# A change to a kernel

A Trainium2 kernel in raw Bass. Each change is traced through the code before it is run; then its result is given, and at the end why.

## The inputs

From the reference program:

~~~python
kernel_name = 'mk_flamingo_gated_d2_seqx_r2_d0c4ad'
~~~

The reference program's inputs, by name, type and shape:

~~~text
x: float32 [4, 1024, 1024]
ctx_2048: float32 [4, 1024, 1024]
g_xattn: float32 [2]
g_ffn: float32 [2]
L0_ffn_weight: float32 [1024, 1024]
L0_ffn_norm_weight: float32 [1024]
L1_ffn_router_w: float32 [1024, 8]
L1_ffn_Wa: float32 [8, 1024, 128]
L1_ffn_Wb: float32 [8, 128, 1024]
~~~

## The kernel

This version passes the check below. Parts that the changes do not touch are left out, as marked.

~~~python
from contextlib import ExitStack
import concourse.bass as bass
from concourse import mybir
P = 128
B, S, D = 4, 1024, 1024
TILES = B * S // P
PER_BATCH = S // P
KB = D // P
HALF = 512
E, RANK = 8, 128
HEAD_ROWS = 128
FP8_MAX, ACT_EPS, W_EPS = 448.0, 1e-4, 1e-6
# ... lines 13 to 20 left out
ROUND_FP8 = 1.5 * 2.0 ** 20
STEP_FP8 = 2.0 ** 20
FP8_MIN_NORMAL = 2.0 ** -6
EXP_MASK = 0x7F80
SPLIT7 = 2.0 ** 17 + 1.0
TINY = 1e-17
F32, F16, BF16 = mybir.dt.float32, mybir.dt.float16, mybir.dt.bfloat16
U32, U16 = mybir.dt.uint32, mybir.dt.uint16
ALU = mybir.AluOpType
ACT = mybir.ActivationFunctionType
AX = mybir.AxisListType
ds = bass.ds
FIRST, LAST = -10, TILES + 1
C_ABS, C_ROUND, C_FILL, C_MAX = 10, 9, 8, 19
PREP = 24
X_RING, C_RING = 7, 12
GROUPS, GROUP_ROWS, CHUNK = 16, 64, 8
HALF_CHUNK = CHUNK // 2
TABLE_STEPS = tuple(PER_BATCH * b - C_ABS for b in range(1, B))
C_GROUPS = ((0, 4), (4, 2), (6, 2), (8, 3), (11, 1))
# ... lines 41 to 47 stand in the diff
        self.sem, self.per = sem, per
    def at(self, tile, k=None, shift=0):
        return tile * self.per + (self.per * shift + (self.per if k is None else k))
def flamingo_two_layers(nc, x, ctx_in, g_xattn, g_ffn, w0, gamma, router_w, wa, wb, out):
    x_rows = x.rearrange("b s d -> (b s) d")
    c_rows = ctx_in.rearrange("b s d -> (b s) d")
    c_columns = ctx_in.rearrange("b (s r) (k q) -> b k s r q", s=GROUPS, k=KB)
    c_sets = ctx_in.rearrange("b (s r) (k q) -> b r s k q", s=GROUPS, k=KB)
    o_rows = out.rearrange("b s d -> (b s) d")
    x1_rows = nc.dram_tensor("x1_scratch", (B * S, D), F32, kind="Internal").ap()
    def rows(t, tile):
        return t[ds(tile * P, P), :]
    with ExitStack() as stack:
        def sb(name, shape, dt=F32):
            return stack.enter_context(nc.sbuf_tensor(name, shape, dt))
        def signal(name, per=1):
            return Signal(stack.enter_context(nc.semaphore(name)), per)
        def signals(name, n, per=1):
            return [signal(f"{name}{i}", per) for i in range(n)]
        tern = sb("tern", [P, KB, D], F16)
        wa_both = sb("wa_both", [P, 2, KB, D], F16)
        wa_hi, wa_lo = wa_both[:, 0], wa_both[:, 1]
        wb_hi, wb_lo = sb("wb_hi", [P, E, D], F16), sb("wb_lo", [P, E, D], F16)
        probs = sb("probs", [P, 2 * KB * D], F16)
        arena = [None, None] + [sb(f"arena{i}", [P, KB * D], F16) for i in range(2, 4)]
        slot = [sb(f"slot{i}", [P, D]) for i in range(14)]
# ... lines 74 to 76 left out
        neg_half, neg_one = sb("neg_half", [P, TILES]), sb("neg_one", [P, 1])
        half_pow = sb("half_pow", [P, 2])
        head_tab = sb("head_tab", [P, TILES, 3])
        row_tab = sb("row_tab", [P, TILES, 2])
        row_ab = sb("row_ab", [P, TILES])
        def lo_hi(t):
            v = t.bitcast(F16) if isinstance(t, bass.AP) else t[:].bitcast(F16)
            return v[:, 0:D], v[:, D:2 * D]
        tiny, used = sb("tiny", [P, 512]), [0]
        def small(n=1):
            used[0] += n
            return tiny[:, used[0] - n:used[0]]
        def quarters(ap):
            return ap.rearrange("p (a n) -> p a n", n=D)
        a2, a3 = quarters(arena[2][:].bitcast(F32)), quarters(arena[3][:].bitcast(F32))
        XP = [a2[:, i] for i in range(4)] + [a3[:, i] for i in range(3)]
        XS = a3[:, 3]
        XSTEP, CSTEP = [[t.bitcast(BF16)[:, i * D:(i + 1) * D] for i in range(2)] for t in (XS, slot[3][:])]
        XC = [slot[i] for i in range(3)]
        GSQ = slot[10]
        XQ = lo_hi(slot[5])
# ... lines 98 to 104 stand in the diff
        wide = slot[13][:, 384:HALF]
        W0T = slot[13][:, HALF:D].bitcast(F16)
# ... lines 107 to 118 stand in the diff
        apart = [small(2 * KB).rearrange("p (k two) -> p k two", two=2)[:, :, 0] for i in range(5)]
        xam, xrec, xsafe, xk = apart[0], apart[1], apart[2], apart[3:5]
        xt2 = small(KB)
        xdh, xdl = (slot[13][:, 192 + i * 32:224 + i * 32].rearrange("p (a k) -> p a k", a=4) for i in range(2))
        BK = PER_BATCH * KB
        own_block, csafe = slot[13][:, HALF:HALF + BK], slot[13][:, HALF + BK:HALF + 2 * BK]
        cjunk = slot[13][:, HALF + 2 * BK:HALF + 3 * BK]
        cam = slot[13][:, HALF + 3 * BK:HALF + 3 * BK + 2 * PER_BATCH].rearrange("p (b i) -> p b i", b=2)
        diag = slot[13][:, D - 2 * P:D].bitcast(F16).rearrange("p (b n) -> p b n", b=2)
        cham, crh, cbm, crb = small(PER_BATCH), small(PER_BATCH), small(), small()
        cmx, cown, crec, crk, cstep = small(), small(), small(), small(2), small(2)
        cdq, ct2, cdh, cdl = small(), small(), small(), small()
        ecol = small(B)
        wst, wfin = small(3 * KB), small(4)
        wsum, wmax = small(), small()
        wsc, winv, wam, winvs, wamp, wab, ocol, rcol = (
            small(), small(), small(3), small(3), small(3), small(),
            small(), small())
        ea, ec, eden, erec = (small(TILES) for i in range(4))
        esum = small(2)
        gmax, gone, groot, gsc, ginv, gq, wgate, c2col = (small() for i in range(8))
        X2, KX, T3, T4 = (slot[0], slot[1], slot[2]), slot[3], slot[5], slot[6]
        Y = T3
        Q2, Q2T = lo_hi(slot[7])
        QHL = (lo_hi(slot[8]), lo_hi(slot[9]))
        K2, V2 = ([arena[2][:, (4 * i + 2 * par) * D:(4 * i + 2 * par + 2) * D] for par in range(2)] for i in range(2))
        P2, T42 = [slot[i][:].bitcast(F16) for i in (12, 13)], slot[10][:].bitcast(F16)
        MT, HT = slot[11][:].bitcast(F16), slot[4][:].bitcast(F16)
# ... lines 147 to 149 left out
        KHL, VHL = [halves(k) for k in K2], [halves(v) for v in V2]
# ... lines 151 to 169 left out
        g_turn, g_spread = accs[0:1, 0, 0:P], accs[:, 1, 0:1]
        def blocks(ap):
            return ap.rearrange("p (k n) -> p k n", k=ap.shape[1] // P)
        def spread(ap, n=P):
            return ap.unsqueeze(2).to_broadcast([P, ap.shape[1], n])
        const_in, ids, gates, rw_in = signal("const_in", 16), signal("ids"), signal("gates"), signal("rw_in", 16)
        gsq, blocked = signal("gsq"), signal("blocked")
        c0_in, c_in = signals("c0_in", len(C_GROUPS), 16 * KB), signals("c_in", C_RING, 16 * CHUNK)
        ca_max, cf_wide, cf_spread = signal("ca_max"), signal("cf_wide", 2), signal("cf_spread")
        cf_d, cf_k, cf_diag, cf_tab = signal("cf_d", 12), signal("cf_k", 2), signal("cf_diag", 2), signal("cf_tab", 4)
        c_a, c_s, c_u, c_q = (signal(f"c_{n}") for n in ("a", "s", "u", "q"))
        c_fill, c_out = signal("c_fill", 2), signal("c_out", 2)
        x_in, x_st, x_rs, x_xc = (signals("x_in", 2, 16), signal("x_st", 4), signal("x_rs"),
                                        signal("x_xc"))
        x_am, x_k, x_v, x_s, x_u, x_q = (signal("x_am", 3), signal("x_k"), signal("x_v"), signal("x_s", 2), signal("x_u"),
                                         signal("x_q"))
        x_d, x_hi, x_lo, x_turned = signal("x_d", 3), signal("x_hi"), signal("x_lo"), signals("x_turned", 2, 32)
        mm1, e_x1, x1_out, e_st, e_sq, e_max = (signal("mm1"), signal("e_x1"), signal("x1_out", 16), signal("e_st"),
                                                signal("e_sq"), signal("e_max"))
        st_in, st_red = signals("st_in", 2, 16), signal("st_red")
# ... lines 190 to 198 stand in the diff
        l3_st, l3_p, l3_t, l3_hi, l3_lo = (signal("l3_st", 3), signal("l3_p", 3), signal("l3_t"), signal("l3_hi"),
                                           signal("l3_lo"))
        kx_in, k_hi, k_lo, k_turned = signal("kx_in", 16), signal("k_hi"), signal("k_lo"), signal("k_turned", 16)
        s_sc, s_mx, s_nb, s_exp, s_ri = (signal("s_sc", 8), signal("s_mx", 8), signal("s_nb", 8),
                                         signal("s_exp", 8), signal("s_ri", 16))
        s_ph, s_pl, s_pv, s_x3 = signal("s_ph", 8), signal("s_pl", 8), signal("s_pv", 2), signal("s_x3", 2)
        s_pt = signal("s_pt0", 16 * KB // 2), signal("s_pt1", 16 * KB // 2)
        l4_st, l4_p, l4_n, l4_t, l4_hi, l4_lo = (signal("l4_st", 3), signal("l4_p", 3), signal("l4_n", 4),
                                                 signal("l4_t"), signal("l4_hi"), signal("l4_lo"))
        m_turned, r_mm, r_d, r_exp, r_comb = (signal("m_turned", 16), signal("r_mm"), signal("r_d", 11),
                                              signal("r_exp"), signal("r_comb", 2))
        h_mm, h_s, h_hi, h_lo, h_turned = (signal("h_mm", 2), signal("h_s", 2), signal("h_hi", 2), signal("h_lo", 2),
                                           signal("h_turned", 16))
        h_part = signals("h_part", 2, 32)
        o_mm, o_x4, o_out = signal("o_mm", 2), signal("o_x4", 2), signal("o_out", 16)
        block = stack.enter_context(nc.Block())
        def weight_tile(kind, r):
            if kind == 0:
                return w0[ds(r * P, P), :]
            if kind == 1:
                return wa[:, ds(r * P, P), :].rearrange("e k r -> k e r")
            return wb[ds(r, 1), :, :].rearrange("e r n -> (e r) n")
        def weight_slot(t, kind):
            return t.rearrange("p (e r) -> p e r", e=E) if kind == 1 else t
        def after(eng, sig, tile, k=None):
            if tile >= 0:
                eng.wait_ge(sig.sem, sig.at(tile, k))
        def is_x(n):
            return 0 <= n < TILES
        def maxima_of(j):
            return [m for m in range(PER_BATCH, TILES) if j == (m - C_MAX + 1 if m < 2 * PER_BATCH else m - C_MAX)]
        def stats_of(j):
            return [t for t in range(2 * KB) if t * STAT_STEPS // (2 * KB) == j]
        def is_c(m, start=0):
            return start <= m < TILES
# ... lines 234 to 237 left out
        def load_c_columns(eng, m, count, k, sig):
            b, i = divmod(m, PER_BATCH)
            at = m % C_RING
            if at == C_RING - 1:
                ring, first = slot[4][:], 0
            else:
                ring, first = (tern, wb_hi, wb_lo)[at // 4][:].rearrange("p e n -> p (e n)").bitcast(F32), at % 4
# ... lines 245 to 257 left out
        def _(sp):
            def load_c(m):
# ... lines 260 to 262 left out
                after(sp, c_q, m + count - 1 - C_RING)
# ... lines 264 to 269 left out
            for n in range(X_EARLY):
                sp.dma_start(XP[n], rows(x_rows, n)).then_inc(x_in[n].sem, 16)
# ... lines 272 to 277 left out
            sp.dma_start(rw_raw, router_w.rearrange("(k p) e -> p k e", p=P)).then_inc(rw_in.sem, 16)
            def load_x(n):
                after(sp, x_xc, n - 2)
                if n >= X_RING:
                    sp.wait_ge(x1_out.sem, x1_out.at(n - X_RING))
                    sp.wait_ge(e_sq.sem, e_sq.at(n - X_RING))
                sp.dma_start(XP[n % X_RING], rows(x_rows, n)).then_inc(x_in[n % 2].sem, 16)
            def load_stat(t):
                kind, r = divmod(t, KB)
                after(sp, st_red, t - 2)
                sp.dma_start(weight_slot(WST[t % 2][:], kind + 1), weight_tile(kind + 1, r)).then_inc(st_in[t % 2].sem, 16)
            def load_sum(t):
                if t == 0:
                    sp.wait_ge(gsq.sem, 1)
                after(sp, s0_red, t - 1)
                if t < KB:
                    sp.dma_start(gamma_b[:], weight_tile(0, t)).then_inc(s0_in.sem, 16)
                else:
                    sp.dma_start(gamma_b[:], gamma.partition_broadcast(P)).then_inc(gamma_in.sem, 16)
            def load_prep(r):
# ... lines 298 to 311 stand in the diff
                after(sp, mm1, n - 2)
                for i in range(2):
                    sp.dma_start_transpose(blocks(XT[n % 2][i]), XHL[n % 2][i]).then_inc(x_turned[n % 2].sem, 16)
            def turn_w0(r):
                sp.wait_ge(w_tern.sem, w_tern.at(r))
                sp.dma_start_transpose(tern[:, :, r * P:(r + 1) * P], W0T).then_inc(w_turned.sem, 16)
            def store_x1(n):
                sp.wait_ge(e_x1.sem, e_x1.at(n))
                sp.dma_start(rows(x1_rows, n), XP[n % X_RING]).then_inc(x1_out.sem, 16)
            load_x(2)
            load_x(3)
            for n in range(X_EARLY):
                turn_x(n)
            for j in range(FIRST, LAST + 1):
                if is_x(j + 5) and j + 5 > 3:
                    load_x(j + 5)
                if is_c(j + C_MAX + 1, C_RING):
                    load_c(j + C_MAX + 1)
                for t in stats_of(j + 1):
                    load_stat(t)
                if is_x(j + 1) and j + 1 >= X_EARLY:
# ... lines 333 to 350 stand in the diff
                after(sp, k_lo, n - 1)
                sp.dma_start(KX[:], rows(c_rows, n)).then_inc(kx_in.sem, 16)
            def load_x1(n):
                if n >= 3:
                    sp.wait_ge(s_x3.sem, s_x3.at(n - 3))
                sp.dma_start(X2[n % 3][:], rows(x1_rows, n)).then_inc(xa_in[n % 3].sem, 16)
            def store_last(h):
                cols = slice(h * HALF, (h + 1) * HALF)
                sp.wait_ge(o_x4.sem, o_x4.at(TILES - 1, h + 1))
                sp.dma_start(rows(o_rows, TILES - 1)[:, cols], X3[(TILES - 1) % 2][:, cols]).then_inc(o_out.sem, 16)
            def turn_hidden_half(n, h):
                sp.wait_ge(h_hi.sem, h_hi.at(n, h + 1))
                sp.wait_ge(h_lo.sem, h_lo.at(n, h + 1))
                after(sp, o_mm, n - 1)
                for part in range(2):
                    first = part * KB + h * KB // 2
                    sp.dma_start_transpose(blocks(HT)[:, first:first + KB // 2], T42[:, first * P:(first + KB // 2) * P])\
                      .then_inc(h_part[h].sem, 16)
            def store_out(n):
                sp.wait_ge(o_x4.sem, o_x4.at(n))
                sp.dma_start(rows(o_rows, n), X3[n % 2]).then_inc(o_out.sem, 16)
# ... lines 372 to 397 left out
            for n in range(-2, TILES + 2):
# ... lines 399 to 415 left out
                if before and n - 2 < TILES - 1:
# ... lines 417 to 426 left out
            for h in range(2):
                turn_hidden_half(TILES - 1, h)
            for h in range(2):
                store_last(h)
            sp.wait_ge(o_out.sem, o_out.at(TILES))
        @block.gpsimd
        def _(pool):
# ... lines 434 to 447 left out
            def x_low(n):
                pool.wait_ge(x_q.sem, x_q.at(n))
# ... lines 450 to 454 left out
            def x_round(n):
# ... lines 456 to 458 left out
                pool.tensor_tensor(XQ[n % 2], XC[n % 3][:], XSTEP[n % 2], ALU.subtract).then_inc(x_q.sem, 1)
            def c_round(m):
                pool.wait_ge(c_u.sem, c_u.at(m))
                after(pool, c_fill, m - 2)
                pool.tensor_tensor(CQ[m % 2], C[m % C_RING], CSTEP[m % 2], ALU.subtract).then_inc(c_q.sem, 1)
# ... lines 464 to 476 left out
            def row_norms(k, first, count):
                cols = slice(first, first + count)
                pool.wait_ge(e_sq.sem, e_sq.at(first + count - 1))
# ... lines 480 to 486 left out
            def weight_factors():
                pool.wait_ge(wf_dve.sem, 10)
                pool.tensor_scalar(wamp[:], winvs[:], AMP, 1.0, ALU.mult, ALU.mult).then_inc(wf_pool.sem, 1)
# ... lines 490 to 501 left out
            for j in range(FIRST, LAST + 1):
# ... lines 503 to 514 left out
                if j == PREP - 1:
                    weight_factors()
                if j == PREP - 4:
                    weight_roots()
                if j == TILES - 1:
                    row_norms(0, 0, TILES - 2)
            row_norms(1, TILES - 2, 2)
# ... lines 522 to 530 left out
            def query_low(n):
                pool.wait_ge(l3_hi.sem, l3_hi.at(n))
                pool.tensor_tensor(QHL[n % 2][1], T3[:], QHL[n % 2][0], ALU.subtract).then_inc(l3_lo.sem, 1)
            def hidden_low(n, h):
                half = slice(h * HALF, (h + 1) * HALF)
                pool.wait_ge(h_hi.sem, h_hi.at(n, h + 1))
                pool.tensor_tensor(T4HL[1][:, half], T4[:, half], T4HL[0][:, half], ALU.subtract).then_inc(h_lo.sem, 1)
# ... lines 538 to 551 left out
            for n in range(-1, TILES + 1):
# ... lines 553 to 580 left out
        def _(act):
            def by_block(dst, src, factors, sig):
                for k in range(KB):
                    a = act.activation(dst[:, k * P:(k + 1) * P], src[:, k * P:(k + 1) * P], ACT.Identity,
                                       scale=factors[:, k:k + 1])
                a.then_inc(sig.sem, 1)
            def centre(n):
# ... lines 588 to 590 left out
                after(act, x_q, n - 3)
                act.activation(XC[n % 3][:], XP[n % X_RING], ACT.Identity, bias=xmv[:, i, 0:1], scale=-1.0)\
# ... lines 593 to 596 left out
            def x_high(n):
                act.wait_ge(x_q.sem, x_q.at(n))
# ... lines 599 to 601 left out
                by_block(XHL[n % 2][0], XQ[n % 2], xdh[:, n % 4], x_hi)
            def c_abs(m):
                b, i = divmod(m, PER_BATCH)
                if i == 0:
                    act.wait_ge(cf_k.sem, cf_k.at(b))
                after(act, c_q, m - 2)
                act.activation(CSTEP[m % 2], C[m % C_RING], ACT.Abs, scale=cstep[:, b % 2:b % 2 + 1]).then_inc(c_a.sem, 1)
            def c_evict(m, half):
                b, i = divmod(m, PER_BATCH)
                act.wait_ge(c_fill.sem, c_fill.at(m, half + 1))
                if i == 0:
                    after(act, mm1, (b - 1) * PER_BATCH - 1)
                r = i * CHUNK + half * HALF_CHUNK
                act.activation(w_out[b % 2][:, :, :, r:r + HALF_CHUNK], filled, ACT.Identity, scale=1.0 / FILL)\
                   .then_inc(c_out.sem, 1)
            def x1_square(n):
                act.wait_ge(e_st.sem, e_st.at(n))
                after(act, e_max, n - 1)
                act.activation(SQ, XP[n % X_RING], ACT.Square, bias=row_tab[:, n, 0:1],
# ... lines 621 to 631 stand in the diff
                   .then_inc(st_red.sem, 1)
            for n in range(X_EARLY):
                centre(n)
            for n in range(X_EARLY):
                x_scale(n)
            for n in range(X_EARLY):
                x_high(n)
            for j in range(FIRST, LAST + 1):
                if j == -5:
                    act.wait_ge(const_in.sem, 48)
                    act.activation(gate[:], gate_in[:], ACT.Tanh).then_inc(gates.sem, 1)
                    act.activation(GSQ[:], gamma_b[:], ACT.Square).then_inc(gsq.sem, 1)
                if j == PREP:
                    act.wait_ge(wf_pool.sem, 5)
                    act.wait_ge(mm1.sem, mm1.at(PREP - 1))
                    act.wait_ge(c_q.sem, c_q.at(TILES - 1))
                if j < 0 and is_c(j + C_ABS):
                    c_abs(j + C_ABS)
                if is_x(j + 1) and j + 1 >= X_EARLY:
                    x_high(j + 1)
                if is_x(j + 2) and j + 2 >= X_EARLY:
                    x_scale(j + 2)
                if is_c(j + C_FILL):
                    c_evict(j + C_FILL, 0)
                if is_x(j + 4) and j + 4 >= X_EARLY:
                    centre(j + 4)
                if is_c(j + C_FILL):
                    c_evict(j + C_FILL, 1)
                for t in stats_of(j):
                    weight_stat(t)
                if j >= 0 and is_c(j + C_ABS):
# ... lines 663 to 668 stand in the diff
            def key_high(n):
                act.wait_ge(kx_in.sem, kx_in.at(n))
                act.activation(KHL[n % 2][0], KX[:], ACT.Identity, scale=head_tab[:, n, 0:1]).then_inc(k_hi.sem, 1)
            def exp(n, c):
                act.wait_ge(s_mx.sem, s_mx.at(n, c + 1))
                act.activation(nbias[c % 2][:], nmx[c % 2][:], ACT.Identity, scale=head_tab[:, n, 1:2]).then_inc(s_nb.sem, 1)
                act.wait_ge(s_nb.sem, s_nb.at(n, c + 1))
                if c >= 2:
                    act.wait_ge(s_pl.sem, s_pl.at(n, c - 1))
                else:
                    after(act, s_pl, n - 1, KB - 1 + c)
                act.activation(PF[c % 2], sc[:, c % 2, :], ACT.Exp, bias=nbias[c % 2][:], scale=head_tab[:, n, 1:2],
                               accum_out=rsum[c % 2][:]).then_inc(s_exp.sem, 1)
            def prob_high(n, c):
                act.wait_ge(s_ri.sem, s_ri.at(n, 2 * c + 2))
                chunks = s_pt[c % 2]
                if n > 0 or c >= 2:
                    act.wait_ge(chunks.sem, chunks.at(n, 16 * (c // 2)))
                act.activation(PH[c % 2], PF[c % 2], ACT.Identity, scale=rinv[c % 2][:]).then_inc(s_ph.sem, 1)
            def query_full(n):
                act.wait_ge(l3_p.sem, l3_p.at(n))
                after(act, s2_y, n)
                act.activation(T3[:], X2[n % 3][:], ACT.Identity, bias=nb3[:], scale=rs3[:]).then_inc(l3_t.sem, 1)
# ... lines 692 to 695 left out
            def rows_full(n):
                act.wait_ge(l4_p.sem, l4_p.at(n))
                act.activation(T4[:], X3[n % 2], ACT.Identity, bias=nb4[:], scale=rs4[:]).then_inc(l4_t.sem, 1)
# ... lines 699 to 710 left out
            for n in range(-1, TILES + 1):
# ... lines 712 to 752 left out
        def _(pe):
# ... lines 754 to 758 left out
            def fill(m, half):
                b, i = divmod(m, PER_BATCH)
                if half == 0:
                    pe.wait_ge(c_q.sem, c_q.at(m))
# ... lines 763 to 767 left out
                    if m - C_FILL == PREP - 2:
                        pe.wait_ge(wf_dve.sem, 6)
                    if m - C_FILL == PREP - 1:
# ... lines 771 to 777 left out
                mm.then_inc(c_fill.sem, 1)
            def product(j, ks):
                w = j // PER_BATCH % 2
                hi, lo = XT[j % 2]
                for k in ks:
                    cols = slice(k * P, (k + 1) * P)
                    for lhs, rhs, start, stop in ((hi, w_hi[w], k == 0, False), (hi, w_lo[w], False, False),
# ... lines 785 to 790 left out
            for j in range(FIRST, TILES):
# ... lines 792 to 805 left out
                if j == PREP - 3:
# ... lines 807 to 810 left out
                if j == PREP - 2:
# ... lines 812 to 869 left out
            def router(n):
                pe.wait_ge(m_turned.sem, m_turned.at(n))
                after(pe, s2_x2, min(n + 2, TILES - 1))
# ... lines 873 to 878 left out
            def hidden(n, h, ks):
# ... lines 880 to 884 left out
                mm = three_pass_half((ACC_H0, ACC_H1)[h], h, MTHL[0], MTHL[1], wa_hi, wa_lo, ks)
                if ks[-1] == KB - 1:
                    mm.then_inc(h_mm.sem, 1)
            def output(n, h, ks):
                if ks[0] == 0:
# ... lines 890 to 892 left out
                    else:
                        after(pe, s2_x2, min(n + 3, TILES - 1))
                mm = three_pass_half((ACC_O0, ACC_O1)[h], h, HTHL[0], HTHL[1], wb_hi, wb_lo, ks)
                if ks[-1] == KB - 1:
                    mm.then_inc(o_mm.sem, 1)
            def output_last(h, ks):
                mm = three_pass_half((ACC_H0, ACC_O1)[h], h, HTHL[0], HTHL[1], wb_hi, wb_lo, ks)
                if ks[-1] == KB - 1:
                    mm.then_inc(o_mm.sem, 1)
            every, early, late = range(KB), range(KB // 2), range(KB // 2, KB)
            for n in range(-1, TILES + 1):
# ... lines 904 to 916 left out
                if before:
                    output(n - 2, 0, late)
# ... lines 919 to 931 left out
                if prev:
                    hidden(n - 1, 1, late)
# ... lines 934 to 937 left out
            pe.wait_ge(h_s.sem, h_s.at(TILES - 1, 1))
            output_last(0, early)
            pe.wait_ge(o_x4.sem, o_x4.at(TILES - 2))
            output_last(1, early)
            pe.wait_ge(h_part[1].sem, h_part[1].at(0))
            output_last(0, late)
            output_last(1, late)
        @block.vector
        def _(dve):
# ... lines 947 to 953 left out
            def x_mask(n):
                dve.wait_ge(x_v.sem, x_v.at(n))
                after(dve, x_q, n - 2)
                dve.tensor_scalar(XSTEP[n % 2].bitcast(U16), XC[n % 3][:].bitcast(U16)[:, 1::2], EXP_MASK, None,
                                  ALU.bitwise_and).then_inc(x_s.sem, 1)
            def x_step(n):
                s = XSTEP[n % 2]
                dve.wait_ge(x_s.sem, x_s.at(n, 1))
                dve.tensor_scalar(s, s, FP8_MIN_NORMAL, ROUND_FP8, ALU.max, ALU.mult).then_inc(x_s.sem, 1)
            def x_add(n):
                v = XC[n % 3][:]
                dve.wait_ge(x_s.sem, x_s.at(n))
                dve.tensor_tensor(v, v, XSTEP[n % 2], ALU.add).then_inc(x_u.sem, 1)
# ... lines 967 to 977 left out
            def x_stats(n):
# ... lines 979 to 981 left out
                row_stats(XP[n % X_RING], xst, xmv[:, i], x_st, n)
# ... lines 983 to 1003 left out
            def x_split(n, part):
                d, hi, lo = xsafe, xdh[:, n % 4], xdl[:, n % 4]
                if part == 0:
                    dve.scalar_tensor_tensor(out=xt2[:], in0=d, scalar=SPLIT7, in1=d, op0=ALU.mult,
                                             op1=ALU.subtract).then_inc(x_d.sem, 1)
                if part == 1:
                    dve.wait_ge(x_d.sem, x_d.at(n, 1))
                    dve.scalar_tensor_tensor(out=hi, in0=d, scalar=SPLIT7, in1=xt2[:], op0=ALU.mult,
                                             op1=ALU.subtract).then_inc(x_d.sem, 1)
                if part == 2:
                    dve.wait_ge(x_d.sem, x_d.at(n, 2))
                    dve.tensor_tensor(lo, d, hi, ALU.subtract).then_inc(x_d.sem, 1)
# ... lines 1016 to 1026 left out
            def c_factors(b):
# ... lines 1028 to 1035 left out
                dve.tensor_tensor_reduce(out=cjunk, in0=csafe, in1=own_block, scale=1.0, scalar=0.0, op0=ALU.mult,
# ... lines 1037 to 1050 left out
                dve.scalar_tensor_tensor(out=ct2[:], in0=cdq[:], scalar=SPLIT7, in1=cdq[:], op0=ALU.mult,
                                         op1=ALU.subtract).then_inc(cf_d.sem, 1)
                dve.wait_ge(cf_d.sem, cf_d.at(b, 10))
                dve.scalar_tensor_tensor(out=cdh[:], in0=cdq[:], scalar=SPLIT7, in1=ct2[:], op0=ALU.mult,
                                         op1=ALU.subtract).then_inc(cf_d.sem, 1)
                dve.wait_ge(cf_d.sem, cf_d.at(b, 11))
                dve.tensor_tensor(cdl[:], cdq[:], cdh[:], ALU.subtract).then_inc(cf_d.sem, 1)
                dve.wait_ge(cf_d.sem, cf_d.at(b, 12))
                turned = ident.rearrange("p (s k) -> p k s", k=KB)
                after(dve, c_fill, (b - 1) * PER_BATCH - 1)
                for part, col in enumerate((cdh, cdl)):
                    dve.tensor_scalar(diag[:, i, part * P:(part + 1) * P].rearrange("p (k s) -> p k s", k=KB), turned,
                                      col[:], FILL, ALU.mult, ALU.mult).then_inc(cf_diag.sem, 1)
                dve.wait_ge(cf_diag.sem, cf_diag.at(b))
            def finish_x1(n):
# ... lines 1066 to 1069 left out
                dve.scalar_tensor_tensor(out=XP[n % X_RING], in0=sc[:, n % 2, :], scalar=ecol[:, b:b + 1], in1=XP[n % X_RING],
# ... lines 1071 to 1073 left out
            def x1_max(n):
                dve.wait_ge(e_sq.sem, e_sq.at(n))
                dve.tensor_tensor_reduce(out=SQ, in0=SQ, in1=GSQ[:], scale=1.0, scalar=0.0, op0=ALU.mult,
# ... lines 1077 to 1096 left out
                dve.wait_ge(wf_dve.sem, 7)
                dve.tensor_scalar(wide[0:1, :], ones[0:1, :], wsum[0:1, :], None, ALU.mult).then_inc(wf_dve.sem, 1)
            def weight_factors():
                dve.wait_ge(wf_pe.sem, 2)
                dve.tensor_scalar(wsc[:], w_spread[:, 0:1], 1.0 / (D * D), SCALE_EPS, ALU.mult, ALU.max)
                dve.tensor_scalar(wam[:], w_spread[:, 1:4], TINY, None, ALU.max).then_inc(wf_dve.sem, 1)
                dve.wait_ge(wf_dve.sem, 9)
                dve.reciprocal(winv[:], wsc[:])
                dve.reciprocal(winvs[:], wam[:]).then_inc(wf_dve.sem, 1)
            def router_split():
                dve.wait_ge(wf_pool.sem, 5)
                dve.tensor_scalar(rw_hl[:, :, 0:E], rw_raw, wamp[:, 2:3], None, ALU.mult).then_inc(wf_dve.sem, 1)
                dve.wait_ge(wf_dve.sem, 11)
                dve.scalar_tensor_tensor(out=rw_hl[:, :, E:2 * E], in0=rw_raw, scalar=wamp[:, 2:3],
                                         in1=rw_hl[:, :, 0:E], op0=ALU.mult, op1=ALU.subtract).then_inc(wf_dve.sem, 1)
            def ternary_round(r):
                dve.wait_ge(w_n.sem, w_n.at(r))
                w = raw(0, r)
                dve.tensor_scalar(w, w, 1.0, -1.0, ALU.min, ALU.max).then_inc(w_clip.sem, 1)
                dve.wait_ge(w_clip.sem, w_clip.at(r))
# ... lines 1117 to 1126 stand in the diff
            for n in range(X_EARLY):
                x_stats(n)
            for n in range(X_EARLY):
                x_max(n)
                x_safe(n)
                x_recip(n)
                x_factor(n)
                for part in range(3):
                    x_split(n, part)
            for n in range(X_EARLY):
                x_mask(n)
                x_step(n)
                x_add(n)
            for m in range(PER_BATCH):
                c_max(m)
            dve.wait_ge(blocked.sem, 1)
            c_widest(0)
            c_factors(0)
            for j in range(FIRST, LAST + 1):
                next_x = is_x(j + 2) and j + 2 >= X_EARLY
                if j in TABLE_STEPS:
                    c_factors((j + C_ABS) // PER_BATCH)
                if j == PREP - 2:
                    weight_widest()
                if j == PREP - 1:
                    weight_factors()
                if j == PREP:
                    router_split()
                if next_x:
                    x_safe(j + 2)
                if is_c(j + C_ROUND):
                    c_step(j + C_ROUND)
                if next_x:
                    x_recip(j + 2)
                    x_split(j + 2, 0)
                    x_factor(j + 2)
                    x_split(j + 2, 1)
                if is_c(j + C_ROUND):
                    c_add(j + C_ROUND)
                if next_x:
                    x_split(j + 2, 2)
# ... lines 1168 to 1183 stand in the diff
                    x_max(j + 3)
                for m in maxima_of(j):
                    c_max(m)
                if SUM_FROM <= j < SUM_FROM + KB:
                    weight_sum(j - SUM_FROM)
                if j + 1 in TABLE_STEPS:
                    c_widest((j + 1 + C_ABS) // PER_BATCH)
                if j == STAT_STEPS - 1:
                    weight_sums()
            dve.tensor_scalar(eden[:], row_tab[:, :, 1], (1.0 + RMS_EPS) / D, RMS_EPS * LN_EPS, ALU.mult,
                              ALU.add).then_inc(g_dve.sem, 1)
            dve.wait_ge(g_dve.sem, 1)
            dve.reciprocal(erec[:], eden[:]).then_inc(g_dve.sem, 1)
            dve.wait_ge(g_dve.sem, 2)
            dve.wait_ge(e_max.sem, e_max.at(TILES - 1))
            dve.tensor_tensor_reduce(out=eden[:], in0=row_ab[:], in1=erec[:], scale=1.0, scalar=0.0, op0=ALU.mult,
                                     op1=ALU.max, accum_out=gmax[:]).then_inc(g_dve.sem, 1)
            dve.wait_ge(g_pe.sem, 1)
            dve.tensor_reduce(gone[0:1, :], g_turn, AX.X, ALU.max).then_inc(g_dve.sem, 1)
            dve.wait_ge(g_pool.sem, 5)
            dve.tensor_scalar(wide[0:1, :], ones[0:1, :], groot[0:1, :], None, ALU.mult).then_inc(g_dve.sem, 1)
            dve.wait_ge(g_pe.sem, 2)
            dve.tensor_scalar(gsc[:], g_spread, SCALE_EPS, None, ALU.max).then_inc(g_dve.sem, 1)
            dve.wait_ge(g_dve.sem, 6)
            dve.reciprocal(ginv[:], gsc[:]).then_inc(g_dve.sem, 1)
            dve.wait_ge(g_dve.sem, 7)
            dve.tensor_scalar(gq[:], ginv[:], QP, None, ALU.mult).then_inc(g_dve.sem, 1)
            dve.wait_ge(g_dve.sem, 8)
            dve.tensor_scalar(row_tab[:, :, 1], ec[:], gq[:], None, ALU.mult).then_inc(g_dve.sem, 1)
# ... lines 1213 to 1219 stand in the diff
            def quantise_full(n):
                dve.wait_ge(xa_in[n % 3].sem, xa_in[n % 3].at(n // 3))
                after(dve, l3_lo, n - 1)
                dve.scalar_tensor_tensor(out=Y[:], in0=X2[n % 3][:], scalar=row_tab[:, n, 0:1], in1=gamma_b[:],
                                         op0=ALU.add, op1=ALU.mult).then_inc(s2_y.sem, 1)
                dve.wait_ge(s2_y.sem, s2_y.at(n, 1))
                dve.tensor_scalar(Y[:], Y[:], row_tab[:, n, 1:2], ROUND_INT, ALU.mult, ALU.add).then_inc(s2_y.sem, 1)
            def quantise_round(n):
                dve.wait_ge(s2_y.sem, s2_y.at(n, 2))
                after(dve, s2_qt, n - 1)
                dve.tensor_scalar(Q2, Y[:], ROUND_INT, QP, ALU.subtract, ALU.min).then_inc(s2_y.sem, 1)
            def finish_x2(n):
                x = X2[n % 3]
                dve.wait_ge(s2_mm.sem, s2_mm.at(n))
                dve.scalar_tensor_tensor(out=x[:], in0=accs[:, ACC_TERN:ACC_TERN + 2, :].rearrange("p h n -> p (h n)"),
                                         scalar=c2col[:], in1=x[:], op0=ALU.mult, op1=ALU.add).then_inc(s2_x2.sem, 1)
                dve.wait_ge(s2_x2.sem, s2_x2.at(n))
                row_stats(x, st3, mv3, l3_st, n)
            def key_low(n):
                dve.wait_ge(k_hi.sem, k_hi.at(n))
                hi, lo = KHL[n % 2]
                dve.scalar_tensor_tensor(out=lo, in0=KX[:], scalar=head_tab[:, n, 0:1], in1=hi, op0=ALU.mult,
                                         op1=ALU.subtract).then_inc(k_lo.sem, 1)
# ... lines 1243 to 1245 left out
            def prob_low(n, c):
                dve.wait_ge(s_ph.sem, s_ph.at(n, c + 1))
                dve.scalar_tensor_tensor(out=PL[c % 2], in0=PF[c % 2], scalar=rinv[c % 2][:], in1=PH[c % 2],
                                         op0=ALU.mult, op1=ALU.subtract).then_inc(s_pl.sem, 1)
            def finish_x3(n, h):
# ... lines 1251 to 1254 left out
                dve.scalar_tensor_tensor(out=X3[n % 2][:, cols], in0=accs[:, ACC_V, :], scalar=head_tab[:, n, 2:3],
                                         in1=X2[n % 3][:, cols], op0=ALU.mult, op1=ALU.add).then_inc(s_x3.sem, 1)
# ... lines 1257 to 1262 left out
            def rows_low(n):
                dve.wait_ge(l4_hi.sem, l4_hi.at(n))
                dve.tensor_tensor(T4HL[1], T4[:], T4HL[0], ALU.subtract).then_inc(l4_lo.sem, 1)
            def route(n):
                k = [0]
                def step(ins):
# ... lines 1269 to 1273 left out
                step(dve.tensor_copy(lg0[:], accs[:, ACC_R, E:2 * E]))
                step(dve.tensor_tensor(lg1[:], accs[:, ACC_R, 0:E], lg0[:], ALU.add))
                step(dve.tensor_scalar(lgt[:], lg1[:], n4[:], rcol[:], ALU.mult, ALU.mult))
                step(dve.max(top8[:], lgt[:]))
                step(dve.tensor_scalar(lneg[:], top8[:, 0:1], -1.0, None, ALU.mult))
                step(dve.max_index(place[:], top8[:], lgt[:]))
                step(dve.tensor_copy(placef[:], place[:]))
                step(dve.tensor_scalar(lone[:], experts[:], placef[:, 0:1], None, ALU.is_equal))
                step(dve.scalar_tensor_tensor(out=lmask[:], in0=experts[:], scalar=placef[:, 1:2], in1=lone[:],
                                              op0=ALU.is_equal, op1=ALU.add))
                dve.wait_ge(r_exp.sem, r_exp.at(n))
                step(dve.tensor_tensor(lpick[:], lexp[:], lmask[:], ALU.mult))
                step(dve.tensor_reduce(lsum[:], lpick[:], AX.X, ALU.add))
# ... lines 1287 to 1297 left out
            def hidden_low(n, h):
                half = slice(h * HALF, (h + 1) * HALF)
                dve.wait_ge(h_hi.sem, h_hi.at(n, h + 1))
                dve.tensor_tensor(T4HL[1][:, half], T4[:, half], T4HL[0][:, half], ALU.subtract).then_inc(h_lo.sem, 1)
            def finish_x4(n, h):
# ... lines 1303 to 1305 left out
                bank = ((ACC_O0, ACC_O1) if n < TILES - 1 else (ACC_H0, ACC_O1))[h]
                dve.scalar_tensor_tensor(out=x[:, cols], in0=accs[:, bank, :], scalar=ocol[:], in1=x[:, cols],
                                         op0=ALU.mult, op1=ALU.add).then_inc(o_x4.sem, 1)
            for n in range(-2, TILES + 2):
# ... lines 1310 to 1370 left out
def kernel(**inputs):
# ... lines 1372 to 1377 left out
    for name in _INS:
        a = _np.ascontiguousarray(inputs[name])
        arrays[f"in_{name}"] = a
        args.append(nc.dram_tensor(f"in_{name}", a.shape, _mybir.dt.from_np(a.dtype), kind="ExternalInput").ap())
    args.append(nc.dram_tensor("out_0", (B, S, D), _mybir.dt.float32, kind="ExternalOutput").ap())
# ... lines 1383 to 1385 left out
~~~

## The check

Each version is built for the chip and then run in the instruction-level simulator with its race detector on. The run must end, and the outputs must be finite and agree with the reference within bounds. A version can fail by a data race, a semaphore race, a deadlock, NaN or inf, wrong values, a read of memory that it has not written, or a refusal by the build. The simulator fills memory that was never written with NaN and refuses most reads of bytes that still belong to an earlier tile.

## Change 1, to the kernel above

~~~diff
--- before.py
+++ after.py
@@ -41,7 +41,7 @@
 C_PAIRS = {12: 2, 13: 0, 14: 2, 15: 0}
 STAT_STEPS, SUM_FROM = 21, 13
 X_EARLY = 2
-PREP_TILES = (25, 26, 27)
+WB_STEPS = ((27, (0, 1)), (28, (2, 3, 4)), (29, (5, 6)), (30, (7,)))
 FILL = 2.0 ** 8
 class Signal:
     def __init__(self, sem, per):
@@ -98,7 +98,6 @@
         XHL = [lo_hi(slot[6]), lo_hi(slot[7])]
         XT = [lo_hi(slot[8]), lo_hi(slot[9])]
         WST = [slot[11], slot[12]]
-        RAW = [slot[11][:], slot[12][:], slot[3][:]]
         ident = slot[13][:, 0:P]
         rw_raw = slot[13][:, P:P + KB * E].rearrange("p (k e) -> p k e", k=KB)
         ones = slot[13][:, 256:256 + P]
@@ -107,12 +106,11 @@
         rings = [quarters(t[:].rearrange("p e n -> p (e n)").bitcast(F32)) for t in (tern, wb_hi, wb_lo)]
         C = [ring[:, i] for ring in rings for i in range(4)][:C_RING - 1] + [slot[4][:]]
         CQ = lo_hi(rings[2][:, 3])
-        RAW_EARLY = [rings[1][:, 2], rings[1][:, 3], rings[2][:, 2]]
-        RAW_LATE = [XP[tile % X_RING] for tile in PREP_TILES]
+        RAW = ((slot[11][:], slot[12][:]), (rings[2][:, 2], rings[2][:, 3]))
+        WB_RAW = [slot[3][:], slot[4][:], slot[2][:], XP[25 % X_RING], XP[26 % X_RING], slot[0][:], XP[27 % X_RING],
+                  slot[1][:]]
         def raw(kind, r):
-            if r % 2 == 0:
-                return RAW[kind]
-            return (RAW_EARLY if r < KB // 2 else RAW_LATE)[kind]
+            return RAW[r % 2][kind]
         w_both = [wa_both[:], probs[:].rearrange("p (t k n) -> p t k n", t=2, k=KB)]
         w_hi, w_lo = [w[:, 0] for w in w_both], [w[:, 1] for w in w_both]
         xst, xmv, xa_, xrstd = small(12), sb("xmv", [P, 2, 2]), small(2), small(4)
@@ -190,9 +188,10 @@
         s0_in, s0_red, gamma_in = signal("s0_in", 16), signal("s0_red"), signal("gamma_in", 16)
         wf_dve, wf_pe, wf_pool = signal("wf_dve"), signal("wf_pe"), signal("wf_pool")
         wf_root = signal("wf_root")
-        wp_in, w_n, w_clip, w_tern, w_turned = (signals("wp_in", 2, 48), signal("w_n"), signal("w_clip"), signal("w_tern"),
+        wp_in, w_n, w_clip, w_tern, w_turned = (signals("wp_in", 2, 32), signal("w_n"), signal("w_clip"), signal("w_tern"),
                                                 signal("w_turned", 16))
-        w_hi_set, w_lo_set = signal("w_hi_set", 2), signal("w_lo_set", 2)
+        wa_hi_set, wa_lo_set = signal("wa_hi_set"), signal("wa_lo_set")
+        wb_in, wb_hi_set, wb_lo_set = signals("wb_in", KB, 16), signal("wb_hi_set"), signal("wb_lo_set")
         g_pool, g_dve, g_pe, go = signal("g_pool"), signal("g_dve"), signal("g_pe"), signal("go")
         xa_in, s2_y, s2_qt, s2_mm, s2_x2 = (signals("xa_in", 3, 16), signal("s2_y", 3), signal("s2_qt", 16),
                                             signal("s2_mm"), signal("s2_x2"))
@@ -298,14 +297,22 @@
                 if r < 2:
                     sp.wait_ge(st_red.sem, st_red.at(2 * KB - 1))
                     sp.wait_ge(c_q.sem, c_q.at(TILES - 1))
+                    if r == 1:
+                        sp.wait_ge(c_fill.sem, c_fill.at(TILES - 1))
                 else:
-                    sp.wait_ge(w_lo_set.sem, w_lo_set.at(r - 2))
+                    sp.wait_ge(wa_lo_set.sem, wa_lo_set.at(r - 2))
                     sp.wait_ge(w_tern.sem, w_tern.at(r - 2))
-                if r == KB // 2 + 1:
-                    sp.wait_ge(x1_out.sem, x1_out.at(PREP_TILES[-1]))
-                    sp.wait_ge(e_sq.sem, e_sq.at(PREP_TILES[-1]))
-                for kind in range(3):
+                for kind in range(2):
                     sp.dma_start(weight_slot(raw(kind, r), kind), weight_tile(kind, r)).then_inc(wp_in[r % 2].sem, 16)
+            def load_wb(r):
+                if r < 2:
+                    sp.wait_ge(c_q.sem, c_q.at(TILES - 1))
+                elif r in (2, 5, 7):
+                    sp.wait_ge(x_q.sem, x_q.at({2: 29, 5: 30, 7: 31}[r]))
+                else:
+                    sp.wait_ge(x1_out.sem, x1_out.at({3: 26, 4: 26, 6: 27}[r]))
+                    sp.wait_ge(e_sq.sem, e_sq.at({3: 26, 4: 26, 6: 27}[r]))
+                sp.dma_start(WB_RAW[r], weight_tile(2, r)).then_inc(wb_in[r].sem, 16)
             def turn_x(n):
                 sp.wait_ge(x_hi.sem, x_hi.at(n))
                 sp.wait_ge(x_lo.sem, x_lo.at(n))
@@ -333,18 +340,20 @@
                     turn_x(j + 1)
                 if PREP <= j < PREP + KB:
                     turn_w0(j - PREP)
+                for step, tiles in WB_STEPS:
+                    for r in tiles if step == j else ():
+                        load_wb(r)
+                if j == TILES:
+                    sp.wait_ge(wb_lo_set.sem, wb_lo_set.at(KB - 1))
+                    sp.wait_ge(x1_out.sem, x1_out.at(TILES - 2))
+                    for n in range(3):
+                        sp.dma_start(X2[n][:], rows(x1_rows, n)).then_inc(xa_in[n].sem, 16)
                 if is_x(j - 1):
                     store_x1(j - 1)
                 if SUM_FROM - 1 <= j < SUM_FROM + KB:
                     load_sum(j - SUM_FROM + 1)
-                for r in range(KB):
-                    late = 1 if r % 2 and r > KB // 2 else 2
-                    if j == PREP - late + r:
-                        load_prep(r)
-            sp.wait_ge(x1_out.sem, x1_out.at(TILES - 1))
-            for n in range(3):
-                sp.dma_start(X2[n][:], rows(x1_rows, n)).then_inc(xa_in[n].sem, 16)
-            sp.wait_ge(w_lo_set.sem, w_lo_set.at(KB - 1))
+                if PREP - 2 <= j < PREP - 2 + KB:
+                    load_prep(j - PREP + 2)
             sp.dma_start(KX[:], rows(c_rows, 0)).then_inc(kx_in.sem, 16)
             sp.wait_ge(go.sem, 1)
             def load_k(n):
@@ -621,11 +630,11 @@
                                accum_out=row_tab[:, n, 1:2]).then_inc(e_sq.sem, 1)
             def weight_high(r):
                 act.wait_ge(wp_in[r % 2].sem, wp_in[r % 2].at(r // 2))
-                if r >= KB // 2:
-                    act.wait_ge(w_lo_set.sem, w_lo_set.at(KB // 2 - 1))
                 act.activation(raw(0, r), raw(0, r), ACT.Identity, scale=winv[:]).then_inc(w_n.sem, 1)
-                act.activation(wa_hi[:, r, :], raw(1, r), ACT.Identity, scale=wamp[:, 0:1]).then_inc(w_hi_set.sem, 1)
-                act.activation(wb_hi[:, r, :], raw(2, r), ACT.Identity, scale=wamp[:, 1:2]).then_inc(w_hi_set.sem, 1)
+                act.activation(wa_hi[:, r, :], raw(1, r), ACT.Identity, scale=wamp[:, 0:1]).then_inc(wa_hi_set.sem, 1)
+            def output_high(r):
+                act.wait_ge(wb_in[r].sem, wb_in[r].at(0))
+                act.activation(wb_hi[:, r, :], WB_RAW[r], ACT.Identity, scale=wamp[:, 1:2]).then_inc(wb_hi_set.sem, 1)
             def weight_stat(t):
                 act.wait_ge(st_in[t % 2].sem, st_in[t % 2].at(t // 2))
                 act.activation(WST[t % 2][:], WST[t % 2][:], ACT.Square, accum_out=wst[:, KB + t:KB + t + 1])\
@@ -663,6 +672,9 @@
                     c_abs(j + C_ABS)
                 if PREP <= j < PREP + KB:
                     weight_high(j - PREP)
+                if TILES - 2 <= j < TILES:
+                    for r in range(KB // 2):
+                        output_high((j - TILES + 2) * KB // 2 + r)
                 if is_x(j - 1):
                     x1_square(j - 1)
             act.wait_ge(go.sem, 1)
@@ -1117,10 +1129,20 @@
                 after(dve, w_turned, r - 1)
                 dve.tensor_scalar(W0T, w, ROUND_INT, ROUND_INT, ALU.add, ALU.subtract).then_inc(w_tern.sem, 1)
             def weight_low(r):
-                dve.wait_ge(w_hi_set.sem, w_hi_set.at(r))
-                for kind, t, hi, col in ((1, wa_lo, wa_hi, 0), (2, wb_lo, wb_hi, 1)):
-                    dve.scalar_tensor_tensor(out=t[:, r, :], in0=raw(kind, r), scalar=wamp[:, col:col + 1], in1=hi[:, r, :],
-                                             op0=ALU.mult, op1=ALU.subtract).then_inc(w_lo_set.sem, 1)
+                dve.wait_ge(wa_hi_set.sem, wa_hi_set.at(r))
+                dve.scalar_tensor_tensor(out=wa_lo[:, r, :], in0=raw(1, r), scalar=wamp[:, 0:1], in1=wa_hi[:, r, :],
+                                         op0=ALU.mult, op1=ALU.subtract).then_inc(wa_lo_set.sem, 1)
+            def output_low(r):
+                dve.wait_ge(wb_hi_set.sem, wb_hi_set.at(r))
+                if r == KB // 2:
+                    dve.wait_ge(w_tern.sem, w_tern.at(KB - 1))
+                    dve.wait_ge(wa_lo_set.sem, wa_lo_set.at(KB - 1))
+                dve.scalar_tensor_tensor(out=wb_lo[:, r, :], in0=WB_RAW[r], scalar=wamp[:, 1:2], in1=wb_hi[:, r, :],
+                                         op0=ALU.mult, op1=ALU.subtract).then_inc(wb_lo_set.sem, 1)
+            def round_x(n):
+                x_mask(n)
+                x_step(n)
+                x_add(n)
             dve.wait_ge(ids.sem, 4)
             dve.tensor_reduce(own_block.rearrange("p (n k) -> p n k", k=KB),
                               ident.rearrange("p (n h k) -> p n k h", h=2, k=KB), AX.X, ALU.max).then_inc(blocked.sem, 1)
@@ -1168,16 +1190,19 @@
                 if PREP < j <= PREP + KB:
                     ternary_round(j - PREP - 1)
                     weight_low(j - PREP - 1)
+                if TILES - 1 <= j <= TILES:
+                    for r in range(KB // 2):
+                        output_low((j - TILES + 1) * KB // 2 + r)
+                if next_x and j >= PREP:
+                    round_x(j + 2)
                 if is_x(j + 4) and j + 4 >= X_EARLY:
                     x_stats(j + 4)
                 if is_x(j - 2):
                     if j == 2:
                         dve.wait_ge(gsq.sem, 1)
                     x1_max(j - 2)
-                if next_x:
-                    x_mask(j + 2)
-                    x_step(j + 2)
-                    x_add(j + 2)
+                if next_x and j < PREP:
+                    round_x(j + 2)
                 if is_x(j - 1):
                     finish_x1(j - 1)
                 if is_x(j + 3) and j + 3 >= X_EARLY:
@@ -1213,7 +1238,8 @@
             dve.tensor_scalar(c2col[:], gsc[:], wgate[:], None, ALU.mult).then_inc(g_dve.sem, 1)
             dve.wait_ge(g_dve.sem, 10)
             dve.wait_ge(gamma_in.sem, gamma_in.at(0))
-            dve.wait_ge(w_lo_set.sem, w_lo_set.at(KB - 1))
+            dve.wait_ge(wa_lo_set.sem, wa_lo_set.at(KB - 1))
+            dve.wait_ge(wb_lo_set.sem, wb_lo_set.at(KB - 1))
             dve.wait_ge(w_turned.sem, w_turned.at(KB - 1))
             dve.wait_ge(x1_out.sem, x1_out.at(TILES - 1))
             dve.tensor_copy(gmax[:], gq[:]).then_inc(go.sem, 1)
~~~

### Trace

1. Hunks in order.
- `PREP_TILES` becomes `WB_STEPS`: wb rows r=0,1 at step 27; 2,3,4 at 28; 5,6 at 29; 7 at 30.
- The `RAW` list goes. `RAW[r % 2][kind]` now has only kinds 0 and 1: slots 11/12 for even r, quarters 2 and 3 of wb_lo for odd r. `WB_RAW` is slots 3, 4, 2, XP[4], XP[5], slot 0, XP[6], slot 1.
- Signals: `wp_in` per 32; `wa_hi_set`, `wa_lo_set`, `wb_hi_set`, `wb_lo_set`; eight `wb_in`.
- SP: `load_prep` changed, `load_wb` added, the X2 loads moved to j == TILES, `load_prep(j - PREP + 2)` each step.
- ACT: `weight_high` loses its wb part, `output_high` runs at steps 30 and 31.
- DVE: `weight_low` split, `output_low` at 31 and 32, `round_x` earlier for j >= 24, `go` waits on both lo sets.

2. Constants: TILES=32, KB=8, PREP=24, and steps run -10 to 33. The visible semaphores come to about 138 after adding ten, below the 256 on the core that the Trainium skill's overview gives, of which some are reserved. No SBUF tensor is added.

3. RAW for odd r. Quarter 2 of wb_lo is C[10], last used by tile 22. Quarter 3 is `CQ`, read by PE fills. Could load_prep(1) overwrite CQ while PE reads it? It waits `c_q.at(TILES - 1)` and then `c_fill.at(TILES - 1)`, i.e. 64, the last fill. Even r uses the WST slots, guarded by `st_red.at(2 * KB - 1)`. All closed.

4. Reuse in load_prep(r), r >= 2. It waits wa_lo_set(r-2) and w_tern(r-2). raw(1) readers are ACT (`wa_hi_set`, waited by `weight_low`) and DVE (`wa_lo_set`). raw(0) is last read by the op that increments `w_tern`. Two DMAs of 16 make 32 per load. Load r on the same parity is issued only after ACT consumed load r-2, so no partial counts from two loads mix.

5. WB_RAW overwrites, row by row. r=0, slot 3 is CSTEP, whose last reader is `c_round(31)`, incrementing c_q. r=1, slot 4 is C[11], last tile 23, also before c_q(31). r=2, slot 2 is XC[29%3]; x_q(29) is its final read. r=5, slot 0 is XC of 30, with x_q(30). r=7, slot 1 is XC of 31, with x_q(31). No later centre reuses them, since tile 32 does not exist.

6. XP rows: 25%7=4, 26%7=5, 27%7=6, and tiles 28 to 31 take 0 to 3. r=3 and 4 wait x1_out(26) and e_sq(26). Can another store meet the x1_out count? At step 28 `load_wb` comes before `store_x1(27)`, so only stores 0 to 26 are issued, and 27*16 requires all of them. r=6 at step 29 waits for 28*16 with stores 0 to 27 issued. Exact again. The square is the last compute reader of XP and waits e_st.

7. X2 loads at j=32. They write slots 0 to 2, the sources of rows 5, 7 and 2. `wb_lo_set.at(KB - 1)` equals 8, after every DVE low part, each behind the ACT high part. x1_out(30) is 31*16 with stores 0 to 30 issued, which is exact, so rows 0 to 2 have landed. store_x1(31) follows from XP[3] to another row. Its completion is still waited by DVE before `go`, and SP reads later x1 rows after `go`. KX in slot 3 loads after the same wb_lo_set wait.

8. wb destinations. `output_high` writes wb_hi, once C[4..7]. ACT waited c_q(31) at PREP. `output_low(0..3)` fills the first two quarters of wb_lo, old C[8] and C[9], via wb_hi_set. Does `output_low(4)` destroy odd raw data still in use? Rows 4 to 7 are exactly quarters 2 and 3. The line `if r == KB // 2` waits w_tern(7) and wa_lo_set(7), which covers raw(0,7) and raw(1,7), and ACT's reads through wa_hi_set(7). The write is ordered.

9. wa writes. w_both[0] is wa_both, used by batch 2, tiles 16 to 23. ACT at PREP waits mm1(23). Batch 3 multiplies from probs, untouched here.

10. Deadlock, opening steps. SP at 22: load_prep(0) needs c_q(31), from `c_round(31)` at Pool step 22, behind `c_add` at DVE step 22. SP at 23: load_prep(1) needs fill(31), PE step 23, which needs evictions by ACT step 23. That ACT step needs load_x(27), issued by SP at 22, and turn_x(24) was issued before the wait. DVE step 23 needs nothing later from SP on the printed lines.

11. Middle. SP 24: turn_w0(0) needs w_tern(0), DVE 25, needing weight_high(0) on ACT 24 and wp_in from SP 22. SP 26 end: load_prep(4) needs weight_low(2), DVE 27, needing weight_high(2) on ACT 26 (SP 24) and w_turned(1) (SP 25). SP 28: x_q(29) comes from Pool behind DVE 27 `round_x(29)`, behind ternary_round(2), already satisfiable; e_sq(26) comes from ACT 27, whose weight_high(3) was loaded at SP 25. SP 29: x_q(30) needs DVE 28, with ternary_round(3) after w_turned(2) from SP 26. SP 30: turn_w0(6) needs DVE 31's ternary_round(6), whose w_n(6) is ACT 30 and load is SP 28; load_wb(7) needs x_q(31), DVE 29.

12. End. ACT 30 takes rows 0 to 3, loaded by SP 28. DVE 31 runs ternary and weight_low(6), then output_low(0..3). ACT 31: weight_high(7) needs load_prep(7), SP 29, behind weight_low(5) on DVE 30; output_high(7) needs SP 30's load, behind only the early part of DVE 31. DVE 31 later needs e_sq(29) from ACT 30 and mm1(30) from a turn at SP 29. DVE 32: w_n(7), then output_low(4..7) with wb_hi_set(7). SP 31's turn_w0(7) needs DVE 32's ternary; SP 32 waits output_low(7). No cycle appears.

13. Reordered `round_x`. At j >= 24 it waits x_v(j+2), from ACT step j before weight_high, centre and square. ACT step j-1 ends in the square of j-2, needing `finish_x1(j-2)` on DVE j-1. ACT does not need DVE step j's x1_max or stats before x_scale. Whether the pool queue places work on x_stats(j+4) ahead of anything x_scale(j+2) needs is in left-out lines; printed names put the factors (`x_factor`) on DVE, before this point.

14. Operands: activation from fp32 SBUF to fp16 and scalar_tensor_tensor with a pointer scalar, all on full partitions starting at 0. The forms are legal and the quadrants equal. WB_RAW shapes are [P, D], matching `weight_tile(2, r)`, which is 128 by 1024. Each wb row is loaded once: 0,1 / 2,3,4 / 5,6 / 7. `raw(2, …)` has no remaining caller in the printed code. `go` waits both sets, so PE and ACT phase-two work stays behind the new writes.

15. Weighing: no printed line leaves an access unordered, a count ambiguous or a cycle. The riskiest access is output_low(4..7) over the odd raw buffers, closed by `dve.wait_ge(wa_lo_set.sem, wa_lo_set.at(KB - 1))` with the w_tern wait; next is load_prep(1) over CQ, closed by the c_fill wait. Remaining doubt lies in left-out pool order and the placement of `SQ`. The forecast is a pass.

Verdict before the run: it passes the check (chance of passing: 85 in 100).

### Result

The version passed the check. It also gave the right result on a Trainium2 chip.

## Why change 1 passed

A near version failed with a semaphore race:

~~~text
SemaphoreRace: SP (I-671) waits for semaphore $154 x1_out >= 432, which can be met by SP (I-643) (incremented it to 432) and also by SP (I-660) (incremented it to 448): on hardware the wait may pass after either.
~~~

From that version to this one:

~~~diff
--- before.py
+++ after.py
@@ -311,6 +311,6 @@
                     sp.wait_ge(x_q.sem, x_q.at({2: 29, 5: 30, 7: 31}[r]))
                 else:
-                    sp.wait_ge(x1_out.sem, x1_out.at({3: 25, 4: 26, 6: 27}[r]))
-                    sp.wait_ge(e_sq.sem, e_sq.at({3: 25, 4: 26, 6: 27}[r]))
+                    sp.wait_ge(x1_out.sem, x1_out.at({3: 26, 4: 26, 6: 27}[r]))
+                    sp.wait_ge(e_sq.sem, e_sq.at({3: 26, 4: 26, 6: 27}[r]))
                 sp.dma_start(WB_RAW[r], weight_tile(2, r)).then_inc(wb_in[r].sem, 16)
             def turn_x(n):
@@ -341,7 +341,10 @@
                 if PREP <= j < PREP + KB:
                     turn_w0(j - PREP)
+                for step, tiles in WB_STEPS:
+                    for r in tiles if step == j else ():
+                        load_wb(r)
                 if j == TILES:
                     sp.wait_ge(wb_lo_set.sem, wb_lo_set.at(KB - 1))
-                    sp.wait_ge(x1_out.sem, x1_out.at(2))
+                    sp.wait_ge(x1_out.sem, x1_out.at(TILES - 2))
                     for n in range(3):
                         sp.dma_start(X2[n][:], rows(x1_rows, n)).then_inc(xa_in[n].sem, 16)
@@ -352,7 +355,4 @@
                 if PREP - 2 <= j < PREP - 2 + KB:
                     load_prep(j - PREP + 2)
-                for step, tiles in WB_STEPS:
-                    for r in tiles if step == j else ():
-                        load_wb(r)
             sp.dma_start(KX[:], rows(c_rows, 0)).then_inc(kx_in.sem, 16)
             sp.wait_ge(go.sem, 1)
@@ -1135,4 +1135,7 @@
             def output_low(r):
                 dve.wait_ge(wb_hi_set.sem, wb_hi_set.at(r))
+                if r == KB // 2:
+                    dve.wait_ge(w_tern.sem, w_tern.at(KB - 1))
+                    dve.wait_ge(wa_lo_set.sem, wa_lo_set.at(KB - 1))
                 dve.scalar_tensor_tensor(out=wb_lo[:, r, :], in0=WB_RAW[r], scalar=wamp[:, 1:2], in1=wb_hi[:, r, :],
                                          op0=ALU.mult, op1=ALU.subtract).then_inc(wb_lo_set.sem, 1)
~~~

The fragile place is the reuse of `XP[26 % X_RING]`, ring slot 5, for wb row 4. All x1 stores count on one semaphore. The Trainium skill's DMA page says that when two DMAs in flight share a semaphore, early engine completions of the later one can fill the count awaited for the earlier. So an x1_out wait for a store that may still be in flight must ask for every store issued so far, except stores whose increments are ordered after those it counts.

Here `load_wb` stands ahead of `store_x1(j - 1)`. At step 28 only stores 0 to 26 are issued and the wait is `x1_out.at(26)` = 27*16 = 432. At step 29 it is 28*16 = 448 with stores 0 to 27 issued. At step 32 `x1_out.at(TILES - 2)` is 31*16 = 496 with stores 0 to 30 issued.

The near version ran `load_wb` after the store. At step 28 `store_x1(27)` was already issued, so the wait for 432 could be met with the help of the increment to 448, as the message says of I-643 and I-660. The only printed x1_out wait for 432 is that of row 4, whose load overwrites the slot that store 26 reads. That version also asked for `at(25)` for row 3, for `at(27)` for row 6 at step 29 with store 28 already issued, and for `x1_out.at(2)` before the X2 loads, all below the issued total, which alone is not a race; the message does not name these. The diff also adds two DVE waits in `output_low`, which do not touch x1_out and play no part in the reported race. Corruption of row 26 on a chip was not run.

The trace in hindsight. The forecast was right. Step 6 decided it: it asked whether another store can meet the count, placed `load_wb` before `store_x1(27)` and recounted 27*16 and 28*16; step 7 did the same with 31*16 at step 32. The near version's message bears out the question of step 6. Steps 13 and 15 left open the pool order and the placement of `SQ`, in lines left out; the simulator pass settles these for the detector, and the chip run adds one right result.

To carry over. When DMA loads are moved within a loop that also issues stores counted on one shared semaphore, check for each wait for a store that may still be in flight that its value equals the total of all increments of that semaphore issued before it, or that those it leaves out are ordered after those it counts, since a later DMA in flight without such an order can help to fill a smaller count.
